# Rescheduling the per-superblock work of the hand-synchronised GAT kernel: split guard and layer-norm stages, earlier accumulator clear, two-item lookahead for the vector leaky writes

A Trainium2 kernel in raw Bass, reviewed for correctness before it was run.

## The reference

~~~python
import numpy as np
import jax
import jax.numpy as jnp
def _softmax(x, axis=-1):
    return jax.nn.softmax(x, axis=axis)
def _gelu(x):
    return jax.nn.gelu(x, approximate=True)
def _silu(x):
    return jax.nn.silu(x)
def _sigmoid(x):
    return jax.nn.sigmoid(x)
def _layernorm(x, axis=-1, eps=1e-5):
    m = jnp.mean(x, axis=axis, keepdims=True)
    v = jnp.var(x, axis=axis, keepdims=True)
    return (x - m) / jnp.sqrt(v + eps)
def _scatter_add(tgt, idx, src, axis=0):
    return tgt.at[idx].add(src)
def _segment_sum(src, seg, n):
    return jax.ops.segment_sum(src, seg, n)
kernel_name = 'mk_adj_resnorm_d1_adj_64_b69400'
def setup_inputs(seed: int = 0):
    np.random.seed(seed)
    _w = jnp.asarray
    def _rec_inputs():
        import jax
        import jax.numpy as jnp
        _gk = jax.random.key(seed)
        x = -9.806e-05 + 1 * jax.random.normal(jax.random.fold_in(_gk, 1), (8192, 64), jnp.float32)
        _a = jax.random.bernoulli(jax.random.fold_in(_gk, 2), 0.000488281, (8192, 8192))
        _a = jnp.logical_or(_a, jnp.swapaxes(_a, -1, -2))
        _a = jnp.logical_or(_a, jnp.eye(8192, dtype=bool))
        adj = _a.astype(jnp.int32)
        return x, adj
    x, adj = _rec_inputs()
    def _L0_gnn_setup():
        import jax, jax.numpy as jnp
        import numpy as np
        ALPHA = 0.2
        NEG_BIG = -9000000000000000.0
        key = jax.random.key(seed)
        k1, k2, k3, k4, k5 = jax.random.split(key, 5)
        N, M, F_in, F_out = (8192, 8192, 64, 64)
        item_embs = jax.random.normal(k1, (N, F_in), dtype=jnp.float32)
        entity_embs = jax.random.normal(k2, (M, F_in), dtype=jnp.float32)
        adj = jax.random.randint(k3, (N, M), 0, 2, dtype=jnp.int32)
        W = jax.random.normal(k4, (F_in, F_out), dtype=jnp.float32)
        a = jax.random.normal(k5, (2 * F_out, 1), dtype=jnp.float32)
        return {'item_embs': item_embs, 'entity_embs': entity_embs, 'adj': adj, 'W': W, 'a': a}
    _L0_gnn_all = _L0_gnn_setup()
    _L0_gnn_in = {k: v for k, v in _L0_gnn_all.items() if k in ('entity_embs', 'W', 'a', )}
    del _L0_gnn_all
    return {
        "x": x,
        "adj": adj,
        "L0_gnn_entity_embs": _L0_gnn_in["entity_embs"],
        "L0_gnn_W": _L0_gnn_in["W"],
        "L0_gnn_a": _L0_gnn_in["a"],
    }
def reference(x, adj, L0_gnn_entity_embs, L0_gnn_W, L0_gnn_a):
    import jax
    import jax.numpy as jnp
    def _L0_gnn_ref(item_embs, entity_embs, adj, W, a):
        import jax, jax.numpy as jnp
        import numpy as np
        ALPHA = 0.2
        NEG_BIG = -9000000000000000.0
        F_out = W.shape[1]
        Wh = item_embs @ W
        We = entity_embs @ W
        a1 = a[:F_out, 0]
        a2 = a[F_out:, 0]
        scores = (Wh @ a1)[:, None] + (We @ a2)[None, :]
        e = jnp.where(scores > 0, scores, ALPHA * scores)
        e = jnp.where(adj > 0, e, NEG_BIG)
        attention = jax.nn.softmax(e, axis=1)
        entity_emb_weighted = attention @ entity_embs
        h_prime = entity_emb_weighted + item_embs
        return jax.nn.elu(h_prime)
    x = _layernorm(x + _L0_gnn_ref(x, L0_gnn_entity_embs, adj, L0_gnn_W, L0_gnn_a), axis=-1)
    return x
_drawn_inputs = setup_inputs
def setup_inputs(seed=0):
    import zlib
    import numpy as np
    out = dict(_drawn_inputs(seed))
    spreads = {}
    factors = {}
    for name, (base, spread) in spreads.items():
        noise = np.random.default_rng([zlib.crc32(name.encode()), seed]).standard_normal(out[name].shape)
        drawn = base * np.exp(spread * noise) if base else spread * noise
        out[name] = jnp.asarray(drawn.astype(out[name].dtype))
    for name, factor in factors.items():
        out[name] = (out[name] * factor).astype(out[name].dtype)
    return out
~~~

## The kernel before

This version passed the check below.

~~~python
from contextlib import ExitStack
import concourse.bass as bass
from concourse import mybir
ALU = mybir.AluOpType
ACT = mybir.ActivationFunctionType
AX_X = mybir.AxisListType.X
F32 = mybir.dt.float32
BF16 = mybir.dt.bfloat16
I32 = mybir.dt.int32
P = 128
ROWS_PER_SB = 512
RB = ROWS_PER_SB // P
GROUP_COLS = 2048
GT = GROUP_COLS // P
SLOTS = 6
EDGE = 2.0 ** -64
FROM_EDGE = 2.0 ** 64
NO_MAX = -3.0e38
ALPHA = 0.2
EPS = 1e-5
LEAD = 5
X_BUFS = 3
CYCLE = 3
ORDER = "ADADAADADA"
ITEMS = []
for _kind in ORDER:
    _first = sum(2 if k == "A" else 1 for k, _, _ in ITEMS)
    ITEMS.append((_kind, _first, sum(1 for k, _, _ in ITEMS if k == _kind)))
NI = len(ITEMS)
NA = ORDER.count("A")
ND = ORDER.count("D")
assert 2 * NA + ND == GT and NA % 2 == 0 and ND == RB
SPREAD_S_AT, KEEP_S_AT = 5, 3
def item_before(kind, nth, back):
    count = NA if kind == "A" else ND
    wrapped = (nth - back) % count
    where = [i for i, (k, _, q) in enumerate(ITEMS) if k == kind and q == wrapped][0]
    return where + NI * ((nth - back) // count)
def build_gat_layer(nc, x, adj, ent, W, a, out):
    N, M = adj.shape
    F = W.shape[0]
    FA = F + 1
    JT = M // P
    G = M // GROUP_COLS
    SB = N // ROWS_PER_SB
    assert W.shape[1] == F and N == SB * ROWS_PER_SB and M == G * GROUP_COLS
    with ExitStack() as ctx:
        def sb_t(name, shape, dt=F32):
            return ctx.enter_context(nc.sbuf_tensor(name, shape, dt))
        def sem(name):
            return ctx.enter_context(nc.semaphore(name))
        adj_in = sb_t("adj_in", [P, RB, GROUP_COLS], I32)
        mask = sb_t("mask", [P, SLOTS, RB, GROUP_COLS], BF16)
        t_row = sb_t("t_row", [P, M], BF16)
        ent_aug = sb_t("ent_aug", [P, JT, FA])
        probs_a = sb_t("probs_a", [P, 2, 2 * ROWS_PER_SB])
        probs_d = sb_t("probs_d", [P, 2, ROWS_PER_SB])
        s_row = sb_t("s_row", [P, 2, ROWS_PER_SB])
        x_sb = sb_t("x_sb", [P, X_BUFS, RB, F])
        t_col = sb_t("t_col", [P, JT])
        t_hi = sb_t("t_hi", [P, JT])
        t_lo = sb_t("t_lo", [P, JT])
        t_below = sb_t("t_below", [P, JT])
        t_ends_part = sb_t("t_ends_part", [P, 2])
        t_ends_col = sb_t("t_ends_col", [2, 1])
        t_ends_diag = sb_t("t_ends_diag", [2, 2])
        t_ends = sb_t("t_ends", [P, 2])
        t_ref = sb_t("t_ref", [P, 1])
        t_least = sb_t("t_least", [P, 1])
        t_shift = sb_t("t_shift", [P, 1])
        ident = sb_t("ident", [P, P])
        ident_bf = sb_t("ident_bf", [P, P], BF16)
        ones = sb_t("ones", [P, P])
        zeros_bf = sb_t("zeros_bf", [P, ROWS_PER_SB], BF16)
        w_in = sb_t("w_in", [F, F])
        w_t = sb_t("w_t", [F, F])
        a_in = sb_t("a_in", [F, 2])
        a_rep = sb_t("a_rep", [F, 2, P])
        wa = sb_t("wa", [P, 2, F])
        ent_sum = sb_t("ent_sum", [P, FA])
        diag = sb_t("diag", [P, 2, ROWS_PER_SB])
        v_diag = sb_t("v_diag", [P, 2, ROWS_PER_SB], BF16)
        s_col = sb_t("s_col", [P, RB])
        t_max_part = sb_t("t_max_part", [P, RB, G])
        t_max = sb_t("t_max", [P, RB])
        top = sb_t("top", [P, RB])
        guard = sb_t("guard", [P, RB])
        v_col = sb_t("v_col", [P, RB])
        no_edge = sb_t("no_edge", [P, 3, RB])
        dot_junk = sb_t("dot_junk", [P, RB, F])
        sums = sb_t("sums", [P, RB, FA])
        inv_den = sb_t("inv_den", [P, RB])
        h = sb_t("h", [P, RB, F])
        h_neg = sb_t("h_neg", [P, RB, F])
        y = sb_t("y", [P, RB, F])
        stat = sb_t("stat", [P, 6, RB])
        rstd_guess = sb_t("rstd_guess", [P, RB])
        minus_half = sb_t("minus_half", [P, RB])
        res = sb_t("res", [P, 2, RB, F])
        z_a = ctx.enter_context(nc.psum_tensor("z_a", [P, 2, 2 * ROWS_PER_SB], F32))
        z_d = ctx.enter_context(nc.psum_tensor("z_d", [P, 2, ROWS_PER_SB], F32))
        acc = ctx.enter_context(nc.psum_tensor("acc", [P, 2, 512], F32))
        small_in = sem("small_in")
        ent_in = sem("ent_in")
        x_in = sem("x_in")
        adj_arrived = [sem(f"adj_arrived{r}") for r in range(RB)]
        pool_done = sem("pool_done")
        consts_made = sem("consts_made")
        setup_pe = sem("setup_pe")
        setup_dve = sem("setup_dve")
        setup_self = sem("setup_self")
        t_diag_made = sem("t_diag_made")
        t_spread = sem("t_spread")
        t_row_made = sem("t_row_made")
        ent_summed = sem("ent_summed")
        banks_marked = sem("banks_marked")
        mask_made = sem("mask_made")
        max_made = sem("max_made")
        guard_made = sem("guard_made")
        s_spread = sem("s_spread")
        s_kept = sem("s_kept")
        guard_step = sem("guard_step")
        sums_step = sem("sums_step")
        finish_step = sem("finish_step")
        var_made = sem("var_made")
        rstd_guessed = sem("rstd_guessed")
        z_a_written = sem("z_a_written")
        z_d_written = sem("z_d_written")
        z_masked = sem("z_masked")
        probs_made = sem("probs_made")
        probs_used = sem("probs_used")
        acc_done = sem("acc_done")
        acc_taken = sem("acc_taken")
        h_made = sem("h_made")
        elu_made = sem("elu_made")
        res_made = sem("res_made")
        out_done = sem("out_done")
        res_stored = sem("res_stored")
        x_tiles = x.rearrange("(s r p) f -> s p r f", r=RB, p=P)
        out_tiles = out.rearrange("(s r p) f -> s p r f", r=RB, p=P)
        scratch = mask[:, SLOTS - 1].bitcast(F32)
        scratch = scratch.rearrange("p r c -> p (r c)")[:, 0:JT * F].rearrange("p (t f) -> p t f", f=F)
        T_SPREADS = JT // RB
        assert (CYCLE * G) % SLOTS == 0 and CYCLE % X_BUFS == 0 and (SB - 4) % CYCLE == 0
        block = ctx.enter_context(nc.Block())
        def pick(tensor, index):
            names = " ".join("abc"[:len(tensor.shape) - 2])
            return tensor[:, bass.ds(index, 1)].rearrange(f"p o {names} -> p (o {names[0]}) {names[1:]}"
                                                          if names else "p o -> p o")
        def wait_apart(engine, *waits):
            values = [(signal, engine.to_reg(value)) for signal, value in waits]
            engine.wait_ge(pool_done, 3)
            for signal, value in values:
                engine.wait_ge(signal, value)
        @block.sync
        def _(sp):
            sp.dma_start(w_in[:], W).then_inc(small_in, 16)
            for c in range(2):
                sp.dma_start(a_in[:, c:c + 1], a[c * F:(c + 1) * F, :]).then_inc(small_in, 16)
            sp.dma_start(ent_aug[:, :, 0:F], ent.rearrange("(t p) f -> p t f", p=P)).then_inc(ent_in, 16)
            def load_group(s, g, fresh=False):
                n = s * G + g
                for r in range(RB):
                    if not fresh:
                        sp.wait_ge(max_made, n * RB + (r + 1 - RB))
                    sp.dma_start(adj_in[:, r, :],
                                 adj[bass.ds((s * RB + r) * P, P), bass.ds(g * GROUP_COLS, GROUP_COLS)]
                                 ).then_inc(adj_arrived[r], 16)
            def load_x(s):
                sp.dma_start(pick(x_sb, s % X_BUFS), x_tiles[bass.ds(s, 1)].rearrange("o p r f -> p (o r) f")
                             ).then_inc(x_in, 16)
            load_group(0, 0, fresh=True)
            sp.dma_start(x_sb[:, 0], x_tiles[0]).then_inc(x_in, 16)
            with sp.Fori(1, G) as g:
                load_group(0, g)
            with sp.Fori(1, X_BUFS) as s:
                with sp.Fori(0, G) as g:
                    load_group(s, g)
                wait_apart(sp, (x_in, s * 16))
                load_x(s)
            with sp.Fori(X_BUFS, SB) as s:
                with sp.Fori(0, G) as g:
                    load_group(s, g)
                wait_apart(sp, (x_in, s * 16), (res_made, s - (X_BUFS - 1)))
                load_x(s)
        @block.gpsimd
        def _(pool):
            nc.gpsimd.memset(ident[:], 0.0).then_inc(pool_done, 1)
            nc.gpsimd.memset(minus_half[:], -0.5).then_inc(pool_done, 1)
            pool.wait_ge(pool_done, 2)
            nc.gpsimd.affine_select(out=ident[:], in_=ident[:], compare_op=ALU.not_equal, fill=1.0, base=0,
                                    pattern=[[-1, P]], channel_multiplier=1).then_inc(pool_done, 1)
            pool.sem_inc(res_stored, 1)
            with pool.Fori(0, SB) as s:
                pool.wait_ge(var_made, s + 1)
                nc.gpsimd.tensor_tensor(rstd_guess[:], stat[:, 2, :], minus_half[:], ALU.pow
                                        ).then_inc(rstd_guessed, 1)
                pool.wait_ge(res_made, s + 1)
                pool.dma_start(out_tiles[bass.ds(s, 1)].rearrange("o p r f -> p (o r) f"),
                               pick(res, s % 2)).then_inc(out_done, 16)
                pool.wait_ge(out_done, s * 16 + 16)
                pool.sem_inc(res_stored, 1)
        @block.scalar
        def _(act):
            for q in range(T_SPREADS):
                act.wait_ge(t_spread, q + 1)
                nc.scalar.activation(t_row[:, q * ROWS_PER_SB:(q + 1) * ROWS_PER_SB], z_a[:, q % 2, 0:ROWS_PER_SB],
                                     ACT.Copy).then_inc(t_row_made, 1)
            def leaky(s, g, k):
                _, first, nth = ITEMS[k]
                n = s * G + g
                wait_apart(act, (probs_made, n * NI + (NI + item_before("A", nth, 2) + 1)))
                for u in range(2):
                    ins = nc.scalar.activation(z_a[:, nth % 2, u * ROWS_PER_SB:(u + 1) * ROWS_PER_SB],
                                               pick(s_row, s % 2), ACT.Relu,
                                               bias=t_hi[:, bass.ds(g * GT + (first + u), 1)])
                ins.then_inc(z_a_written, 1)
            def exponential(s, g, k):
                kind, first, nth = ITEMS[k]
                n = s * G + g
                wait_apart(act, (z_masked, n * NI + (SLOTS * NI + k + 1)),
                           (probs_used, n * NI + (NI + item_before(kind, nth, 2) + 1)))
                z, probs = (z_a, probs_a) if kind == "A" else (z_d, probs_d)
                for u in range(2 if kind == "A" else 1):
                    cols = slice(u * ROWS_PER_SB, (u + 1) * ROWS_PER_SB)
                    ins = nc.scalar.activation(probs[:, nth % 2, cols], z[:, nth % 2, cols], ACT.Exp,
                                               bias=t_lo[:, bass.ds(g * GT + (first + u), 1)])
                ins.then_inc(probs_made, 1)
            def group(s, g, following=None):
                for k in range(1, NI):
                    if ITEMS[k][0] == "A":
                        leaky(s, g, k)
                    exponential(s, g, k - 1)
                if following is not None:
                    leaky(*following, 0)
                exponential(s, g, NI - 1)
            def elu(s):
                act.wait_ge(h_made, s + 1)
                nc.scalar.activation(h_neg[:], h_neg[:], ACT.Exp).then_inc(elu_made, 1)
            def superblock(s, first=False, last=False):
                group(s, 0, (s, 1))
                if not first:
                    elu(s - 1)
                with act.Fori(1, G - 1) as g:
                    group(s, g, (s, g + 1))
                if last:
                    group(s, G - 1)
                else:
                    for k in range(1, NI):
                        if ITEMS[k][0] == "A":
                            leaky(s, G - 1, k)
                        exponential(s, G - 1, k - 1)
                    act.wait_ge(s_kept, s + 2)
                    leaky(s + 1, 0, 0)
                    exponential(s, G - 1, NI - 1)
            act.sem_inc(probs_made, NI)
            act.wait_ge(banks_marked, 1)
            act.wait_ge(s_kept, 1)
            leaky(0, 0, 0)
            superblock(0, first=True)
            with act.Fori(1, SB - 1) as s:
                superblock(s)
            superblock(SB - 1, last=True)
            elu(SB - 1)
        @block.tensor
        def _(pe):
            pe.wait_ge(small_in, 48)
            pe.wait_ge(consts_made, 1)
            pe.transpose(acc[0:F, 0, 0:F], w_in[:], ident[0:F, 0:F]).then_inc(setup_pe, 1)
            pe.wait_ge(setup_dve, 1)
            for c in range(2):
                mm = pe.matmul(acc[:, 0, c * F:(c + 1) * F], a_rep[:, c, :], w_t[:], start=True, stop=True)
            mm.then_inc(setup_pe, 1)
            pe.wait_ge(setup_dve, 4)
            pe.transpose(acc[0:2, 1, 0:P], t_ends_part[:], ident[:]).then_inc(setup_pe, 1)
            pe.wait_ge(setup_dve, 6)
            pe.matmul(acc[:, 1, 0:2], ones[0:2, :], t_ends_diag[:], start=True, stop=True).then_inc(setup_pe, 1)
            for q in range(T_SPREADS):
                pe.wait_ge(t_diag_made, q + 1)
                if q >= 2:
                    pe.wait_ge(t_row_made, q - 1)
                pe.matmul(z_a[:, q % 2, 0:ROWS_PER_SB], ones[:], diag[:, q % 2, :], start=True, stop=True
                          ).then_inc(t_spread, 1)
            for t in range(JT):
                mm = pe.matmul(acc[:, 0, 0:FA], ones[:], ent_aug[:, t, :], start=(t == 0), stop=(t == JT - 1))
            mm.then_inc(ent_summed, 1)
            pe.wait_ge(t_row_made, T_SPREADS)
            for half in range(2):
                for b in range(2):
                    pe.matmul(z_a[:, half, b * ROWS_PER_SB:(b + 1) * ROWS_PER_SB], zeros_bf[:, 0:P], zeros_bf[:],
                              start=True, stop=True)
                mm = pe.matmul(z_d[:, half, :], zeros_bf[:, 0:P], zeros_bf[:], start=True, stop=True)
            mm.then_inc(banks_marked, 1)
            def add_mask(s, g, k, parity):
                kind, first, nth = ITEMS[k]
                n = s * G + g
                if kind == "A":
                    pe.wait_ge(z_a_written, n * NA + (nth + 1))
                    banks = [z_a[:, nth % 2, 0:ROWS_PER_SB], z_a[:, nth % 2, ROWS_PER_SB:2 * ROWS_PER_SB]]
                else:
                    pe.wait_ge(z_d_written, n * ND + (nth + 1))
                    banks = [z_d[:, nth % 2, :]]
                slot = pick(mask, n % SLOTS)
                for u, z in enumerate(banks):
                    for r in range(RB):
                        mm = pe.matmul(z[:, r * P:(r + 1) * P], slot[:, r, (first + u) * P:(first + u + 1) * P],
                                       v_diag[:, parity, r * P:(r + 1) * P],
                                       start=False, stop=True, skip_group_check=True)
                mm.then_inc(z_masked, 1)
            def weigh(s, g, k, parity):
                kind, first, nth = ITEMS[k]
                n = s * G + g
                pe.wait_ge(probs_made, n * NI + (NI + k + 1))
                for u in range(2 if kind == "A" else 1):
                    for r in range(RB):
                        c = (u * RB + r) * P
                        lhs = probs_a[:, nth % 2, c:c + P] if kind == "A" else probs_d[:, nth % 2, c:c + P]
                        mm = pe.matmul(acc[:, parity, r * FA:(r + 1) * FA], lhs, pick(ent_aug, g * GT + (first + u)),
                                       start=False, stop=True, skip_group_check=True)
                mm.then_inc(probs_used, 1)
            def spread_s(s, parity):
                pe.wait_ge(guard_made, s + 1)
                pe.matmul(acc[:, parity, :], ones[:], diag[:, 0, :], start=True, stop=True).then_inc(s_spread, 1)
            def clear_acc(s, parity):
                pe.wait_ge(s_kept, s + 1)
                pe.matmul(acc[:, parity, 0:RB * FA], zeros_bf[:, 0:P], zeros_bf[:, 0:RB * FA], start=True, stop=True)
            def superblock(s, parity, last=False):
                add_mask(s, 0, 1, parity)
                clear_acc(s, parity)
                weigh(s, 0, 0, parity)
                for k in range(2, NI):
                    add_mask(s, 0, k, parity)
                    weigh(s, 0, k - 1, parity)
                add_mask(s, 1, 0, parity)
                weigh(s, 0, NI - 1, parity)
                with pe.Fori(1, G - 1) as g:
                    for k in range(1, NI):
                        add_mask(s, g, k, parity)
                        weigh(s, g, k - 1, parity)
                    add_mask(s, g + 1, 0, parity)
                    weigh(s, g, NI - 1, parity)
                for k in range(1, NI):
                    add_mask(s, G - 1, k, parity)
                    weigh(s, G - 1, k - 1, parity)
                    if not last and k == SPREAD_S_AT:
                        spread_s(s + 1, 1 - parity)
                if not last:
                    add_mask(s + 1, 0, 0, 1 - parity)
                weigh(s, G - 1, NI - 1, parity)
            pe.sem_inc(z_masked, SLOTS * NI)
            pe.sem_inc(probs_used, NI)
            spread_s(0, 0)
            add_mask(0, 0, 0, 0)
            superblock(0, 0)
            with pe.Fori(1, SB - 1, 2) as s:
                superblock(s, 1)
                superblock(s + 1, 0)
            superblock(SB - 1, 1, last=True)
        @block.vector
        def _(dve):
            nc.vector.memset(ones[:], 1.0).then_inc(setup_self, 1)
            nc.vector.memset(zeros_bf[:], 0.0).then_inc(setup_self, 1)
            nc.vector.memset(ent_aug[:, :, F:FA], 1.0).then_inc(setup_self, 1)
            dve.wait_ge(pool_done, 3)
            nc.vector.tensor_copy(ident_bf[:], ident[:]).then_inc(setup_self, 1)
            dve.wait_ge(setup_self, 4)
            dve.sem_inc(consts_made, 1)
            dve.wait_ge(small_in, 48)
            for c in range(2):
                nc.vector.tensor_scalar(a_rep[:, c, :], ones[0:F, :], a_in[:, c:c + 1], None, ALU.mult
                                        ).then_inc(setup_self, 1)
            dve.wait_ge(setup_pe, 1)
            dve.wait_ge(setup_self, 6)
            nc.vector.tensor_copy(w_t[:], acc[0:F, 0, 0:F]).then_inc(setup_dve, 1)
            dve.wait_ge(setup_pe, 2)
            nc.vector.tensor_copy(wa[:].rearrange("p c f -> p (c f)"), acc[:, 0, 0:2 * F]).then_inc(setup_dve, 1)
            dve.wait_ge(ent_in, 16)
            dve.wait_ge(setup_dve, 2)
            nc.vector.tensor_tensor(scratch, ent_aug[:, :, 0:F],
                                    wa[:, 1:2, :].broadcast_to([P, JT, F]), ALU.mult).then_inc(setup_dve, 1)
            dve.wait_ge(setup_dve, 3)
            nc.vector.tensor_reduce(t_col[:], scratch, AX_X, ALU.add).then_inc(setup_self, 1)
            dve.wait_ge(setup_self, 7)
            nc.vector.tensor_scalar(t_hi[:], t_col[:], 1.0 - ALPHA, None, ALU.mult)
            nc.vector.tensor_scalar(t_below[:], t_col[:], -1.0, None, ALU.mult).then_inc(setup_self, 1)
            nc.vector.tensor_reduce(t_ends_part[:, 0:1], t_col[:], AX_X, ALU.max)
            dve.wait_ge(setup_self, 8)
            nc.vector.tensor_reduce(t_ends_part[:, 1:2], t_below[:], AX_X, ALU.max).then_inc(setup_dve, 1)
            dve.wait_ge(setup_pe, 3)
            nc.vector.tensor_reduce(t_ends_col[:], acc[0:2, 1, 0:P], AX_X, ALU.max).then_inc(setup_dve, 1)
            dve.wait_ge(setup_dve, 5)
            nc.vector.tensor_scalar(t_ends_diag[:], ident[0:2, 0:2], t_ends_col[:], None, ALU.mult
                                    ).then_inc(setup_dve, 1)
            dve.wait_ge(setup_pe, 4)
            nc.vector.tensor_copy(t_ends[:], acc[:, 1, 0:2]).then_inc(setup_self, 1)
            dve.wait_ge(setup_self, 9)
            nc.vector.tensor_scalar(t_ref[:], t_ends[:, 0:1], 1.0, None, ALU.add)
            nc.vector.tensor_scalar(t_shift[:], t_ends[:, 1:2], ALPHA, 1.0, ALU.mult, ALU.add).then_inc(setup_self, 1)
            dve.wait_ge(setup_self, 10)
            nc.vector.tensor_scalar(t_below[:], t_col[:], t_ref[:], None, ALU.subtract).then_inc(setup_self, 1)
            nc.vector.tensor_scalar(t_lo[:], t_col[:], ALPHA, t_shift[:], ALU.mult, ALU.add)
            nc.vector.tensor_tensor(t_least[:], t_ends[:, 1:2], t_ref[:], ALU.add).then_inc(setup_self, 1)
            dve.wait_ge(setup_self, 12)
            nc.vector.tensor_scalar(t_least[:], t_least[:], -EDGE, None, ALU.mult).then_inc(setup_self, 1)
            for q in range(T_SPREADS):
                if q >= 2:
                    dve.wait_ge(t_spread, q - 1)
                for c in range(RB):
                    ins = nc.vector.tensor_scalar(diag[:, q % 2, c * P:(c + 1) * P], ident[:],
                                                  t_below[:, RB * q + c:RB * q + c + 1], None, ALU.mult)
                ins.then_inc(t_diag_made, 1)
            dve.wait_ge(ent_summed, 1)
            nc.vector.tensor_copy(ent_sum[:], acc[:, 0, 0:FA]).then_inc(setup_self, 1)
            dve.wait_ge(setup_self, 14)
            dve.wait_ge(t_row_made, T_SPREADS)
            def make_mask(s, phase, g, r, fresh=False):
                n = s * G + g
                dve.wait_ge(adj_arrived[r], n * 16 + 16)
                if not fresh:
                    dve.wait_ge(z_masked, n * NI + NI)
                nc.vector.tensor_scalar(mask[:, (phase * G + g) % SLOTS, r, :], adj_in[:, r, :], 0.0, EDGE,
                                        ALU.is_le, ALU.max).then_inc(mask_made, 1)
            def find_max(s, phase, g, r):
                wait_apart(dve, (mask_made, (s * G + g) * RB + (r + 1)))
                spent = adj_in[:, r, :].bitcast(BF16)[:, 0:GROUP_COLS]
                nc.vector.tensor_tensor_reduce(spent, mask[:, (phase * G + g) % SLOTS, r, :],
                                               t_row[:, g * GROUP_COLS:(g + 1) * GROUP_COLS],
                                               1.0, NO_MAX, ALU.mult, ALU.max,
                                               t_max_part[:, r, g:g + 1]).then_inc(max_made, 1)
            def leaky(s, g, nth):
                first = [q[1] for q in ITEMS if q[0] == "D"][nth]
                n = s * G + g
                dve.wait_ge(probs_made, n * NI + (NI + item_before("D", nth, 2) + 1))
                nc.vector.tensor_scalar(z_d[:, nth % 2, :], pick(s_row, s % 2),
                                        t_hi[:, bass.ds(g * GT + first, 1)], 0.0, ALU.add, ALU.max
                                        ).then_inc(z_d_written, 1)
            def chain(signal, rounds_done, steps):
                taken = []
                def then(ins):
                    taken.append(1)
                    assert len(taken) <= steps
                    ins.then_inc(signal, 1)
                    dve.wait_ge(signal, rounds_done * steps + len(taken))
                return then
            def make_guard(s, phase):
                then = chain(guard_step, s, 7)
                wait_apart(dve, (x_in, s * 16 + 16))
                xs = x_sb[:, phase % X_BUFS]
                for r in range(RB):
                    ins = nc.vector.tensor_tensor_reduce(dot_junk[:, r, :], xs[:, r, :], wa[:, 0, :], 1.0, 0.0,
                                                         ALU.mult, ALU.add, s_col[:, r:r + 1])
                then(ins)
                for r in range(RB):
                    nc.vector.tensor_scalar(diag[:, 0, r * P:(r + 1) * P], ident[:], s_col[:, r:r + 1], 1.0 - ALPHA,
                                            ALU.mult, ALU.mult)
                dve.wait_ge(max_made, s * (G * RB) + G * RB)
                then(nc.vector.tensor_reduce(t_max[:], t_max_part[:], AX_X, ALU.max))
                nc.vector.tensor_scalar(pick(no_edge, s % 3), t_max[:], -0.5, None, ALU.is_lt)
                then(nc.vector.tensor_scalar(top[:], t_max[:], t_least[:], FROM_EDGE, ALU.max, ALU.mult))
                then(nc.vector.scalar_tensor_tensor(out=top[:], in0=top[:], scalar=t_ref[:], in1=s_col[:],
                                                    op0=ALU.add, op1=ALU.add))
                then(nc.vector.scalar_tensor_tensor(out=guard[:], in0=top[:], scalar=ALPHA, in1=top[:],
                                                    op0=ALU.mult, op1=ALU.max))
                then(nc.vector.scalar_tensor_tensor(out=v_col[:], in0=s_col[:], scalar=ALPHA, in1=guard[:],
                                                    op0=ALU.mult, op1=ALU.subtract))
                then(nc.vector.tensor_scalar(v_col[:], v_col[:], t_shift[:], -1.0, ALU.subtract, ALU.min))
                for r in range(RB):
                    ins = nc.vector.tensor_scalar(pick(v_diag, s % 2)[:, r * P:(r + 1) * P],
                                                  ident_bf[:], v_col[:, r:r + 1], FROM_EDGE, ALU.mult, ALU.mult)
                ins.then_inc(guard_made, 1)
            def keep_s(s):
                dve.wait_ge(s_spread, s + 1)
                nc.vector.tensor_copy(pick(s_row, s % 2), pick(acc, s % 2)).then_inc(s_kept, 1)
                dve.wait_ge(s_kept, s + 1)
            def take_sums(s):
                then = chain(sums_step, s, 2)
                xs = pick(x_sb, s % X_BUFS)
                ne = pick(no_edge, s % 3)
                acc_rb = pick(acc, s % 2)[:, 0:RB * FA].rearrange("p (r f) -> p r f", r=RB)
                dve.wait_ge(probs_used, s * (G * NI) + (G * NI + NI))
                for r in range(RB):
                    ins = nc.vector.scalar_tensor_tensor(out=sums[:, r, :], in0=ent_sum[:], scalar=ne[:, r:r + 1],
                                                         in1=acc_rb[:, r, :], op0=ALU.mult, op1=ALU.add)
                ins.then_inc(acc_taken, 1)
                dve.wait_ge(acc_taken, s + 1)
                then(nc.vector.reciprocal(inv_den[:], sums[:, :, F]))
                for r in range(RB):
                    ins = nc.vector.scalar_tensor_tensor(out=h[:, r, :], in0=sums[:, r, 0:F], scalar=inv_den[:, r:r + 1],
                                                         in1=xs[:, r, :], op0=ALU.mult, op1=ALU.add)
                then(ins)
                nc.vector.tensor_scalar(h_neg[:], h[:], 0.0, None, ALU.min).then_inc(h_made, 1)
            def finish(s, first=False):
                then = chain(finish_step, s, 11)
                xs = pick(x_sb, s % X_BUFS)
                mean, ss, var, half, g2, rstd = (stat[:, q, :] for q in range(6))
                then(nc.vector.tensor_scalar(y[:], h[:], 0.0, -1.0, ALU.max, ALU.add))
                then(nc.vector.tensor_tensor(y[:], y[:], xs, ALU.add))
                dve.wait_ge(elu_made, s + 1)
                then(nc.vector.tensor_tensor(y[:], y[:], h_neg[:], ALU.add))
                then(nc.vector.tensor_reduce(ss, y[:], AX_X, ALU.add))
                then(nc.vector.tensor_scalar(mean, ss, 1.0 / F, None, ALU.mult))
                for r in range(RB):
                    ins = nc.vector.tensor_scalar(y[:, r, :], y[:, r, :], mean[:, r:r + 1], None, ALU.subtract)
                then(ins)
                for r in range(RB):
                    ins = nc.vector.tensor_tensor_reduce(dot_junk[:, r, :], y[:, r, :], y[:, r, :], 1.0, 0.0,
                                                         ALU.mult, ALU.add, ss[:, r:r + 1])
                then(ins)
                nc.vector.tensor_scalar(var, ss, 1.0 / F, EPS, ALU.mult, ALU.add).then_inc(var_made, 1)
                dve.wait_ge(rstd_guessed, s + 1)
                then(nc.vector.tensor_tensor(g2, rstd_guess[:], rstd_guess[:], ALU.mult))
                then(nc.vector.tensor_tensor(half, g2, var, ALU.mult))
                then(nc.vector.tensor_scalar(half, half, -0.5, 1.5, ALU.mult, ALU.add))
                then(nc.vector.tensor_tensor(rstd, half, rstd_guess[:], ALU.mult))
                dve.wait_ge(res_stored, s + 1)
                for r in range(RB):
                    ins = nc.vector.tensor_scalar(pick(res, s % 2)[:, r, :], y[:, r, :], rstd[:, r:r + 1], None, ALU.mult)
                ins.then_inc(res_made, 1)
            def group(s, g, made=None, extra=None):
                for nth in range(ND):
                    if made is not None:
                        make_mask(*made, nth)
                    leaky(s, g, nth)
                    if made is not None:
                        find_max(*made, nth)
                    if extra and nth in extra:
                        extra[nth]()
            def superblock(s, phase, first=False, ahead=2):
                for g in range(G):
                    extra = {}
                    if g == 0 and not first:
                        extra[0] = lambda: take_sums(s - 1)
                    if g < G - 1:
                        made = (s + 1, (phase + 1) % CYCLE, g + 1) if ahead else None
                    else:
                        made = (s + 2, (phase + 2) % CYCLE, 0) if ahead > 1 else None
                        if ahead:
                            make_guard(s + 1, (phase + 1) % CYCLE)
                            extra[KEEP_S_AT] = lambda: keep_s(s + 1)
                        if not first:
                            finish(s - 1)
                    group(s, g, made, extra)
            for g in range(G):
                for r in range(RB):
                    make_mask(0, 0, g, r, fresh=True)
                    find_max(0, 0, g, r)
            make_guard(0, 0)
            keep_s(0)
            for r in range(RB):
                make_mask(1, 1, 0, r, fresh=True)
                find_max(1, 1, 0, r)
            superblock(0, 0, first=True)
            with dve.Fori(1, SB - 3, CYCLE) as s:
                for c in range(CYCLE):
                    superblock(s + c, (1 + c) % CYCLE)
            superblock(SB - 3, (SB - 3) % CYCLE)
            superblock(SB - 2, (SB - 2) % CYCLE, ahead=1)
            superblock(SB - 1, (SB - 1) % CYCLE, ahead=0)
            take_sums(SB - 1)
            finish(SB - 1)
def kernel(**inputs):
    import numpy as _np
    import concourse.bacc as _bacc
    from concourse.bass_utils import run_bass_kernel_spmd as _run
    names = ["x", "adj", "L0_gnn_entity_embs", "L0_gnn_W", "L0_gnn_a"]
    nc = _bacc.Bacc("TRN2", target_bir_lowering=False, num_devices=1)
    arrays, args = {}, []
    for name in names:
        v = _np.ascontiguousarray(inputs[name])
        arrays[f"in_{name}"] = v
        args.append(nc.dram_tensor(f"in_{name}", v.shape, mybir.dt.from_np(v.dtype), kind="ExternalInput").ap())
    out = nc.dram_tensor("out", inputs["x"].shape, F32, kind="ExternalOutput").ap()
    build_gat_layer(nc, *args, out)
    return _run(nc, [arrays], core_ids=[0]).results[0]["out"]
~~~

## The change

The change spreads the per-superblock work of the vector engine over the four column groups, so that no single group carries a long serial chain. `make_guard` is split into `make_s` and `make_guard`, and `finish` into `center` and `normalize`. Each stage is pinned to a (group, row-block) place through `at`. The vector engine writes its leaky scores two items ahead, and the tensor engine spreads s and clears the next accumulator inside the last group of the preceding superblock, so its group loop no longer needs a peeled first trip.

~~~diff
--- before.py
+++ after.py
@@ -29,9 +29,10 @@
 NI = len(ITEMS)
 NA = ORDER.count("A")
 ND = ORDER.count("D")
 assert 2 * NA + ND == GT and NA % 2 == 0 and ND == RB
-SPREAD_S_AT, KEEP_S_AT = 5, 3
+D_AT = [i for i, (k, _, _) in enumerate(ITEMS) if k == "D"]
+SPREAD_S_AT, CLEAR_AT = 1, 8
 def item_before(kind, nth, back):
     count = NA if kind == "A" else ND
     wrapped = (nth - back) % count
     where = [i for i, (k, _, q) in enumerate(ITEMS) if k == kind and q == wrapped][0]
@@ -118,11 +119,14 @@
         max_made = sem("max_made")
         guard_made = sem("guard_made")
         s_spread = sem("s_spread")
         s_kept = sem("s_kept")
+        s_made = sem("s_made")
+        s_diag_made = sem("s_diag_made")
         guard_step = sem("guard_step")
         sums_step = sem("sums_step")
-        finish_step = sem("finish_step")
+        center_step = sem("center_step")
+        normalize_step = sem("normalize_step")
         var_made = sem("var_made")
         rstd_guessed = sem("rstd_guessed")
         z_a_written = sem("z_a_written")
         z_d_written = sem("z_d_written")
@@ -318,23 +322,15 @@
                         mm = pe.matmul(acc[:, parity, r * FA:(r + 1) * FA], lhs, pick(ent_aug, g * GT + (first + u)),
                                        start=False, stop=True, skip_group_check=True)
                 mm.then_inc(probs_used, 1)
             def spread_s(s, parity):
-                pe.wait_ge(guard_made, s + 1)
+                pe.wait_ge(s_diag_made, s + 1)
                 pe.matmul(acc[:, parity, :], ones[:], diag[:, 0, :], start=True, stop=True).then_inc(s_spread, 1)
             def clear_acc(s, parity):
                 pe.wait_ge(s_kept, s + 1)
                 pe.matmul(acc[:, parity, 0:RB * FA], zeros_bf[:, 0:P], zeros_bf[:, 0:RB * FA], start=True, stop=True)
             def superblock(s, parity, last=False):
-                add_mask(s, 0, 1, parity)
-                clear_acc(s, parity)
-                weigh(s, 0, 0, parity)
-                for k in range(2, NI):
-                    add_mask(s, 0, k, parity)
-                    weigh(s, 0, k - 1, parity)
-                add_mask(s, 1, 0, parity)
-                weigh(s, 0, NI - 1, parity)
-                with pe.Fori(1, G - 1) as g:
+                with pe.Fori(0, G - 1) as g:
                     for k in range(1, NI):
                         add_mask(s, g, k, parity)
                         weigh(s, g, k - 1, parity)
                     add_mask(s, g + 1, 0, parity)
@@ -343,14 +339,19 @@
                     add_mask(s, G - 1, k, parity)
                     weigh(s, G - 1, k - 1, parity)
                     if not last and k == SPREAD_S_AT:
                         spread_s(s + 1, 1 - parity)
+                    if not last and k == CLEAR_AT:
+                        clear_acc(s + 1, 1 - parity)
                 if not last:
+                    pe.wait_ge(guard_made, s + 2)
                     add_mask(s + 1, 0, 0, 1 - parity)
                 weigh(s, G - 1, NI - 1, parity)
             pe.sem_inc(z_masked, SLOTS * NI)
             pe.sem_inc(probs_used, NI)
             spread_s(0, 0)
+            clear_acc(0, 0)
+            pe.wait_ge(guard_made, 1)
             add_mask(0, 0, 0, 0)
             superblock(0, 0)
             with pe.Fori(1, SB - 1, 2) as s:
                 superblock(s, 1)
@@ -412,13 +413,12 @@
             dve.wait_ge(ent_summed, 1)
             nc.vector.tensor_copy(ent_sum[:], acc[:, 0, 0:FA]).then_inc(setup_self, 1)
             dve.wait_ge(setup_self, 14)
             dve.wait_ge(t_row_made, T_SPREADS)
-            def make_mask(s, phase, g, r, fresh=False):
+            def make_mask(s, phase, g, r):
                 n = s * G + g
                 dve.wait_ge(adj_arrived[r], n * 16 + 16)
-                if not fresh:
-                    dve.wait_ge(z_masked, n * NI + NI)
+                dve.wait_ge(z_masked, n * NI + NI)
                 nc.vector.tensor_scalar(mask[:, (phase * G + g) % SLOTS, r, :], adj_in[:, r, :], 0.0, EDGE,
                                         ALU.is_le, ALU.max).then_inc(mask_made, 1)
             def find_max(s, phase, g, r):
                 wait_apart(dve, (mask_made, (s * G + g) * RB + (r + 1)))
@@ -426,12 +426,12 @@
                 nc.vector.tensor_tensor_reduce(spent, mask[:, (phase * G + g) % SLOTS, r, :],
                                                t_row[:, g * GROUP_COLS:(g + 1) * GROUP_COLS],
                                                1.0, NO_MAX, ALU.mult, ALU.max,
                                                t_max_part[:, r, g:g + 1]).then_inc(max_made, 1)
-            def leaky(s, g, nth):
-                first = [q[1] for q in ITEMS if q[0] == "D"][nth]
-                n = s * G + g
-                dve.wait_ge(probs_made, n * NI + (NI + item_before("D", nth, 2) + 1))
+            def leaky(s, g, nth, fresh=False):
+                first = ITEMS[D_AT[nth]][1]
+                if not fresh:
+                    dve.wait_ge(probs_made, (s * G + g) * NI + (NI + item_before("D", nth, 2) + 1))
                 nc.vector.tensor_scalar(z_d[:, nth % 2, :], pick(s_row, s % 2),
                                         t_hi[:, bass.ds(g * GT + first, 1)], 0.0, ALU.add, ALU.max
                                         ).then_inc(z_d_written, 1)
             def chain(signal, rounds_done, steps):
@@ -441,19 +441,22 @@
                     assert len(taken) <= steps
                     ins.then_inc(signal, 1)
                     dve.wait_ge(signal, rounds_done * steps + len(taken))
                 return then
-            def make_guard(s, phase):
-                then = chain(guard_step, s, 7)
+            def make_s(s, phase):
                 wait_apart(dve, (x_in, s * 16 + 16))
                 xs = x_sb[:, phase % X_BUFS]
                 for r in range(RB):
                     ins = nc.vector.tensor_tensor_reduce(dot_junk[:, r, :], xs[:, r, :], wa[:, 0, :], 1.0, 0.0,
                                                          ALU.mult, ALU.add, s_col[:, r:r + 1])
-                then(ins)
-                for r in range(RB):
-                    nc.vector.tensor_scalar(diag[:, 0, r * P:(r + 1) * P], ident[:], s_col[:, r:r + 1], 1.0 - ALPHA,
-                                            ALU.mult, ALU.mult)
+                ins.then_inc(s_made, 1)
+                dve.wait_ge(s_made, s + 1)
+                for r in range(RB):
+                    ins = nc.vector.tensor_scalar(diag[:, 0, r * P:(r + 1) * P], ident[:], s_col[:, r:r + 1],
+                                                  1.0 - ALPHA, ALU.mult, ALU.mult)
+                ins.then_inc(s_diag_made, 1)
+            def make_guard(s):
+                then = chain(guard_step, s, 6)
                 dve.wait_ge(max_made, s * (G * RB) + G * RB)
                 then(nc.vector.tensor_reduce(t_max[:], t_max_part[:], AX_X, ALU.max))
                 nc.vector.tensor_scalar(pick(no_edge, s % 3), t_max[:], -0.5, None, ALU.is_lt)
                 then(nc.vector.tensor_scalar(top[:], t_max[:], t_least[:], FROM_EDGE, ALU.max, ALU.mult))
@@ -488,12 +491,12 @@
                     ins = nc.vector.scalar_tensor_tensor(out=h[:, r, :], in0=sums[:, r, 0:F], scalar=inv_den[:, r:r + 1],
                                                          in1=xs[:, r, :], op0=ALU.mult, op1=ALU.add)
                 then(ins)
                 nc.vector.tensor_scalar(h_neg[:], h[:], 0.0, None, ALU.min).then_inc(h_made, 1)
-            def finish(s, first=False):
-                then = chain(finish_step, s, 11)
+            def center(s):
+                then = chain(center_step, s, 6)
                 xs = pick(x_sb, s % X_BUFS)
-                mean, ss, var, half, g2, rstd = (stat[:, q, :] for q in range(6))
+                mean, ss = stat[:, 0, :], stat[:, 1, :]
                 then(nc.vector.tensor_scalar(y[:], h[:], 0.0, -1.0, ALU.max, ALU.add))
                 then(nc.vector.tensor_tensor(y[:], y[:], xs, ALU.add))
                 dve.wait_ge(elu_made, s + 1)
                 then(nc.vector.tensor_tensor(y[:], y[:], h_neg[:], ALU.add))
@@ -501,8 +504,11 @@
                 then(nc.vector.tensor_scalar(mean, ss, 1.0 / F, None, ALU.mult))
                 for r in range(RB):
                     ins = nc.vector.tensor_scalar(y[:, r, :], y[:, r, :], mean[:, r:r + 1], None, ALU.subtract)
                 then(ins)
+            def normalize(s):
+                then = chain(normalize_step, s, 5)
+                ss, var, half, g2, rstd = (stat[:, q, :] for q in range(1, 6))
                 for r in range(RB):
                     ins = nc.vector.tensor_tensor_reduce(dot_junk[:, r, :], y[:, r, :], y[:, r, :], 1.0, 0.0,
                                                          ALU.mult, ALU.add, ss[:, r:r + 1])
                 then(ins)
@@ -515,50 +521,66 @@
                 dve.wait_ge(res_stored, s + 1)
                 for r in range(RB):
                     ins = nc.vector.tensor_scalar(pick(res, s % 2)[:, r, :], y[:, r, :], rstd[:, r:r + 1], None, ALU.mult)
                 ins.then_inc(res_made, 1)
-            def group(s, g, made=None, extra=None):
-                for nth in range(ND):
-                    if made is not None:
-                        make_mask(*made, nth)
-                    leaky(s, g, nth)
-                    if made is not None:
-                        find_max(*made, nth)
-                    if extra and nth in extra:
-                        extra[nth]()
+            def group(s, g, made, extra, last=False):
+                for r in range(RB):
+                    if made:
+                        make_mask(*made, r)
+                    if r < RB - 2:
+                        leaky(s, g, r + 2)
+                    elif g < G - 1:
+                        leaky(s, g + 1, r - (RB - 2))
+                    elif not last:
+                        leaky(s + 1, 0, r - (RB - 2))
+                    if made:
+                        find_max(*made, r)
+                    for stage in extra.get((g, r), []):
+                        stage()
             def superblock(s, phase, first=False, ahead=2):
+                following = (phase + 1) % CYCLE
+                extra = {}
+                def at(g, r, stage):
+                    extra.setdefault((g, r), []).append(stage)
+                if not first:
+                    at(0, 1, lambda: take_sums(s - 1))
+                    at(1, 1, lambda: center(s - 1))
+                    at(1, 3, lambda: normalize(s - 1))
+                if ahead:
+                    at(2, 1, lambda: make_s(s + 1, following))
+                    at(2, 3, lambda: make_guard(s + 1))
+                    at(3, 1, lambda: keep_s(s + 1))
                 for g in range(G):
-                    extra = {}
-                    if g == 0 and not first:
-                        extra[0] = lambda: take_sums(s - 1)
                     if g < G - 1:
-                        made = (s + 1, (phase + 1) % CYCLE, g + 1) if ahead else None
+                        made = (s + 1, following, g + 1) if ahead else None
                     else:
                         made = (s + 2, (phase + 2) % CYCLE, 0) if ahead > 1 else None
-                        if ahead:
-                            make_guard(s + 1, (phase + 1) % CYCLE)
-                            extra[KEEP_S_AT] = lambda: keep_s(s + 1)
-                        if not first:
-                            finish(s - 1)
-                    group(s, g, made, extra)
+                    if first and g == 0:
+                        group(s, g, (s + 1, following, 0), extra)
+                        for r in range(RB):
+                            make_mask(*made, r)
+                            find_max(*made, r)
+                    else:
+                        group(s, g, made, extra, last=not ahead)
             for g in range(G):
                 for r in range(RB):
-                    make_mask(0, 0, g, r, fresh=True)
+                    make_mask(0, 0, g, r)
                     find_max(0, 0, g, r)
-            make_guard(0, 0)
+            make_s(0, 0)
+            make_guard(0)
             keep_s(0)
-            for r in range(RB):
-                make_mask(1, 1, 0, r, fresh=True)
-                find_max(1, 1, 0, r)
+            for nth in range(2):
+                leaky(0, 0, nth, fresh=True)
             superblock(0, 0, first=True)
             with dve.Fori(1, SB - 3, CYCLE) as s:
                 for c in range(CYCLE):
                     superblock(s + c, (1 + c) % CYCLE)
             superblock(SB - 3, (SB - 3) % CYCLE)
             superblock(SB - 2, (SB - 2) % CYCLE, ahead=1)
             superblock(SB - 1, (SB - 1) % CYCLE, ahead=0)
             take_sums(SB - 1)
-            finish(SB - 1)
+            center(SB - 1)
+            normalize(SB - 1)
 def kernel(**inputs):
     import numpy as _np
     import concourse.bacc as _bacc
     from concourse.bass_utils import run_bass_kernel_spmd as _run
~~~

## The check

The check is the build for the chip, then a run in the instruction-level simulator with its race detector on. The run must end, and the outputs must be finite and agree with the reference within bounds. The ways it can end:

A. it passes
B. a data race: two accesses to the same memory (SBUF, PSUM or DRAM) that nothing orders, a PSUM bank conflict among them
C. a semaphore race: a wait that different increments can meet, or an increment or clear that is not ordered with a wait and can change what the wait sees
D. deadlock or hang: instructions wait on each other for ever, whether the build finds the cycle, the simulator stops, or the run times out
E. NaN or inf turns up in an output or on the way
F. wrong values: finite, but they differ from the reference by more than the check allows
G. a read of memory that was never written or still holds another tile's data, or an access out of bounds
H. the build refuses the kernel: no space, an operand or instruction that the hardware rules do not allow, or a check of the builder such as low-precision accumulation
I. the chip stops the program with an error

## The review, before the run

Constants: G=4, SB=16, NI=10, NA=6, ND=4, `D_AT`=[1,3,6,8]; n = 4s+g.

**Accumulator banks (least trusted).**
- `spread_s(s+1)` now runs after k=1 of group 3 and overwrites the bank that held the sums of s-1. It waits for `s_diag_made` ≥ s+2, which comes from `make_s(s+1)` at (2,1). On DVE that follows `take_sums(s-1)` at (0,1), where `dve.wait_ge(acc_taken, ...)` has drained the bank reads.
- `clear_acc(s+1)` at k=8 waits for `s_kept` ≥ s+2, so `keep_s(s+1)` has read the bank. Meanwhile `weigh(s)` uses the other bank.
- No later `start=True` reaches the cleared bank before its weighs. The PSUM page's rule that such a matmul clears a whole bank's bits is therefore respected.

**Deadlock around `keep_s`.**
- `keep_s(s+1)` at (3,1) follows `leaky(s,3,3)`, which needs exp(s,3,3), hence `add_mask(s,3,3)`. That comes after `spread_s` on PE, whose input was made at DVE (2,1).
- PE at k=8 needs only that `keep_s`, and ACT waits for `s_kept` only after exp(s,3,8). No cycle.
- `make_s(s+1)` needs x(s+1). SP issues it after group (s+1,3), which needs find_max of (s+1,2), done in DVE group 1. The added `res_made` ≥ s-1 comes from superblock s-1.

**Leaky lookahead.**
- The waits are 10n+7, 10n+9, 10n+12 and 10n+14, meaning exp of the D item two earlier, counting the initial 10. Each such exp needs a leaky write that DVE issued two calls earlier.
- `z_d_written` order stays consecutive: 2 in the prologue, 4 per group, 2 in the last group, 256 in all.
- The two `fresh` calls follow `keep_s(0)`. Its `s_spread` wait orders them after PE's bank-marking matmuls.
- `leaky(s+1,0,0)` at (3,2) follows `keep_s(s+1)`, which waits for its own `s_kept`.

**Masks.**
- `make_mask` now always waits for `z_masked` ≥ 10n+10. n=0..5 asks for 10..60, and `pe.sem_inc(z_masked, SLOTS * NI)` gives 60 with no dependence on masks.
- From n=6 the wait means group n-6 is fully masked, which is exactly the slot being reused.
- Production order is 0..3, then 4 and 5 in the special first group, then one group each up to 63. `mask_made`, `max_made` and adj reuse therefore keep their numbering.
- PE sees finished masks and `v_diag` through `pe.wait_ge(guard_made, s + 2)`, or ≥ 1 in the prologue.

**Guard.** `make_guard(s+1)` at (2,3) runs after find_max(s+1,3,3), so its `max_made` target is met. The next write to `t_max_part` comes in group 3. `v_diag` of s-1 is free, because group 2's mask wait covers group (s,1).

**Other reuse.**
- `diag[:,0]`: `keep_s` waited for the previous spread.
- `s_row`: exp(s,3,3) implies that all of ACT's reads for s-1 are done.
- `s_col`: `s_made` is waited on before use, as the VectorE page requires for a same-engine read after write.
- `x_sb`: reload waits for `res_made`, which follows `center`.
- `dot_junk`, `y` and `stat`: stages are separated by completed chains.

**Chains.** guard 6, center 6, normalize 5 match the `then` calls, so the products rounds × steps are exact. `range(1, 6)` yields the same five stat rows as before.

**Elu.** `center(s-1)` at (1,1) waits for ACT's elu after group (s,0). That needs `h_made` from (0,1), earlier on DVE.

**Tail.** `last=not ahead` suppresses leaky(16). Superblock 14 still prepares 15. `take_sums`, `center` and `normalize` finish s=15. No stale names remain: `finish_step`, `KEEP_S_AT` and the old mask `fresh` flag are all gone.

**Numerics and shapes.** The formulas and tensors are untouched, and the few new semaphores fit.

Chances: A 0.86, B 0.04, C 0.02, D 0.04, E 0.005, F 0.015, G 0.005, H 0.01, I 0.005.

Forecast: A

## The result

The version passed the check.

## An earlier try

An earlier version of this change deadlocked:

~~~text
DeadlockException: Deadlock detected!
simulate(): machine quiescent with 8 timeline(s) still parked — deadlock:
  core 0 I-300: parked on SemWait { wait: SyncWait { sync_type: semaphore, id: 128, ant_name: Some("var_made"), wait_mode: sem_ge_reg, wait_value: None, wait_reg: Some("Pool_tmp_297") }, receive_overhead_ns: 35 }
  core 0 I-448: parked on SemWait { wait: SyncWait { sync_type: semaphore, id: 132, ant_name: Some("z_masked"), wait_mode: sem_ge_reg, wait_value: None, wait_reg: Some("Activation_val_67_442") }, receive_overhead_ns: 4 }
  core 0 I-6708: parked on SemWait { wait: SyncWait { sync_type: semaphore, id: 103, ant_name: Some("adj_arrived0"), wait_mode: sem_ge_imm, wait_value: Some(96), wait_reg: None }, receive_overhead_ns: 7 }
  core 0 I-6710: parked on DeviceAcquire { device: Engine { engine: DVE, component: WAIT_STAGE }, role: OTHER, parts: DeviceParts { mask: 65535, mode: 0 } }
  core 0 I-6712: parked on DeviceAcquire { device: Engine { engine: DVE, component: WAIT_STAGE }, role: OTHER, parts: DeviceParts { mask: 65535, mode: 0 } }
[cut]
~~~

From that version to this one:

~~~diff
--- before.py
+++ after.py
@@ -414,11 +414,10 @@
             nc.vector.tensor_copy(ent_sum[:], acc[:, 0, 0:FA]).then_inc(setup_self, 1)
             dve.wait_ge(setup_self, 14)
             dve.wait_ge(t_row_made, T_SPREADS)
-            def make_mask(s, phase, g, fresh, r):
+            def make_mask(s, phase, g, r):
                 n = s * G + g
                 dve.wait_ge(adj_arrived[r], n * 16 + 16)
-                if not fresh:
-                    dve.wait_ge(z_masked, n * NI + NI)
+                dve.wait_ge(z_masked, n * NI + NI)
                 nc.vector.tensor_scalar(mask[:, (phase * G + g) % SLOTS, r, :], adj_in[:, r, :], 0.0, EDGE,
                                         ALU.is_le, ALU.max).then_inc(mask_made, 1)
             def find_max(s, phase, g, r):
@@ -523,9 +522,9 @@
                 for r in range(RB):
                     ins = nc.vector.tensor_scalar(pick(res, s % 2)[:, r, :], y[:, r, :], rstd[:, r:r + 1], None, ALU.mult)
                 ins.then_inc(res_made, 1)
-            def group(s, g, masks, extra, last=False):
-                for r in range(RB):
-                    for made in masks:
+            def group(s, g, made, extra, last=False):
+                for r in range(RB):
+                    if made:
                         make_mask(*made, r)
                     if r < RB - 2:
                         leaky(s, g, r + 2)
@@ -533,8 +532,8 @@
                         leaky(s, g + 1, r - (RB - 2))
                     elif not last:
                         leaky(s + 1, 0, r - (RB - 2))
-                    for made in masks:
-                        find_max(*made[:3], r)
+                    if made:
+                        find_max(*made, r)
                     for stage in extra.get((g, r), []):
                         stage()
             def superblock(s, phase, first=False, ahead=2):
@@ -545,22 +544,26 @@
                 if not first:
                     at(0, 1, lambda: take_sums(s - 1))
                     at(1, 1, lambda: center(s - 1))
-                    at(2, 0, lambda: normalize(s - 1))
+                    at(1, 3, lambda: normalize(s - 1))
                 if ahead:
-                    at(2, 2, lambda: make_s(s + 1, following))
-                    at(3, 0, lambda: make_guard(s + 1))
+                    at(2, 1, lambda: make_s(s + 1, following))
+                    at(2, 3, lambda: make_guard(s + 1))
                     at(3, 1, lambda: keep_s(s + 1))
                 for g in range(G):
                     if g < G - 1:
-                        masks = [(s + 1, following, g + 1, first and g == 0)] if ahead else []
+                        made = (s + 1, following, g + 1) if ahead else None
                     else:
-                        masks = [(s + 2, (phase + 2) % CYCLE, 0, False)] if ahead > 1 else []
+                        made = (s + 2, (phase + 2) % CYCLE, 0) if ahead > 1 else None
                     if first and g == 0:
-                        masks.insert(0, (s + 1, following, 0, True))
-                    group(s, g, masks, extra, last=not ahead)
+                        group(s, g, (s + 1, following, 0), extra)
+                        for r in range(RB):
+                            make_mask(*made, r)
+                            find_max(*made, r)
+                    else:
+                        group(s, g, made, extra, last=not ahead)
             for g in range(G):
                 for r in range(RB):
-                    make_mask(0, 0, g, True, r)
+                    make_mask(0, 0, g, r)
                     find_max(0, 0, g, r)
             make_s(0, 0)
             make_guard(0)
~~~

## Which parts matter

Each of these was run through the same check:

- the change without its part at lines 347 to 420 (from `if not last:`) of the kernel before: gave wrong values ("output 0 (8192, 64): relative error 8.688e-01 (under 2e-2 is asked for); farthest at (1407, 7): 2.9850807189941406 for -2.3277084827423096")

## Why

**Adjacency buffer in the first group.** `adj_in` has one slot per row block r.
- SP refills slot r for group n only after `max_made` reaches `n * RB + (r + 1 - RB)`. For n=5, r=0 that is 17, the count reached by `find_max` of n=4, r=0.
- The change makes n=4 and n=5 in one group. It runs `group(s, g, (s + 1, following, 0), extra)` for all four r, and only then the n=5 loop. All 20 `find_max` of n=0..4 stand before DVE's first wait for n=5.
- The earlier try ran `for made in masks: make_mask(*made, r)`. In DVE code order its r=0 trip was `make_mask` n=4, `make_mask` n=5, leaky, `find_max` n=4.
- There DVE waits for `adj_arrived0` ≥ 5·16+16 = 96, the printed value. SP's load for that value waits for 17, whose `find_max` stands after DVE's wait.
- SP's own park is not in the part of the listing shown. It follows from `load_group`.

**Mask slots.** All masks now wait for `z_masked` ≥ 10n+10. For n=0..5 that is 10..60, and `pe.sem_inc(z_masked, SLOTS * NI)` supplies 60 without needing any mask. The prologue itself asks for up to 40 (n=3), so a preload below 40 would leave DVE waiting there (not run).

**Accumulator clear.** `spread_s` leaves the s values in 512 columns of the next bank with their written-bits set, and `weigh` uses `start=False`.
- `clear_acc(s + 1, 1 - parity)` at k=8, and `clear_acc(0, 0)` in the prologue, first put zeros in the 260 of those columns that `weigh` uses.
- The run without the part around these lines ended with wrong values, relative error 8.688e-01. This fits sums added onto s.
- The farthest point is in row 1407, superblock 2, so the prologue clear alone cannot account for it.

**Place of the clear.** It waits for `s_kept`, given by `keep_s(s + 1)` at (3,1).
- On DVE that follows `leaky(s, 3, 3)`, which needs the exponential of item 3, and so `add_mask(s, 3, 3)` on PE.
- PE issues that before k=8. With `CLEAR_AT` at 1 or 2, PE would wait before issuing what `keep_s` needs (not run).

**Place of the spread.** `spread_s(s + 1)` overwrites the bank with the sums of s-1. It waits for `s_diag_made`, given by `make_s` at (2,1). On DVE that comes after `take_sums(s - 1)` at (0,1), which waits for `acc_taken`. A `make_s` placed before `take_sums` would remove this cover (not run); by reading, `add_mask(s, 3, 1)`, which PE issues before the spread, would still wait through `z_d_written` for a leaky write that DVE issues at (2,2).

**Place of the guard.** `make_guard(s + 1)` at (2,3) runs just after the `find_max` that completes its `max_made` target.
- At (2,2) DVE would wait for a count that only its own later instruction gives (not run).
- The earlier try had it at (3,0), after a `find_max` for s+2 had already replaced `t_max_part[:, 0, 0:1]`. That run deadlocked first, so the effect is not shown.

**Not settled.** The part left out also holds the two `guard_made` waits and the `fresh` test of `make_mask`, and its first line is at the edge of the in-loop clear.
- By reading, a mask call without `fresh` waits either way.
- By reading, `guard_made` is also covered by `z_a_written`: ACT's leaky waits for `s_kept`, which on DVE follows `make_guard`.
- Neither was run alone. The try and the final version also differ in three stage places, so the mask order is not isolated by a run.

## On a chip

The simulator pass leaves open the real engine timing and whether the rescheduling saves any time, which nothing shown measures. The accumulator rests on written-bits that, according to the Trainium skill, page "PSUM — Partial Sum Buffer", persist on the chip across kernels; the code covers this with `start=True` in `spread_s` and `clear_acc`, but no chip run is shown.

## The review in hindsight

The forecast was right. What decided it was following each new PE wait back to a DVE place and checking that the place needs only PE work issued earlier: "PE at k=8 needs only that `keep_s`" and "That comes after `spread_s` on PE". The review also placed the clear after `keep_s` and before the weighs; it did not say what a missing clear would do, which the run with that part left out suggests.

One real gap is the adjacency buffer. "`mask_made`, `max_made` and adj reuse therefore keep their numbering" looks at the order of groups only. `adj_in` holds one slot per row block, so the order inside a row block matters too: `find_max` of n=4 must stand before the wait of `make_mask` for n=5. The final code satisfies this, but the review did not count 17 against 96, and this is exactly where the earlier try deadlocked.

## What to carry to other kernels

When work for two groups is merged into one loop over single-buffered slots, check in the consumer's code order that the instruction freeing a slot stands before the wait for its next load; group order and semaphore totals alone do not show this. When a clear of an accumulating PSUM bank is moved, check that a wait still orders it after the last reader of what the bank held and that it comes before the first `start=False` matmul. Then check that the wait in front of it needs nothing its own engine issues later.
